# A change to a kernel

A Trainium2 kernel in Tile for eight cores. Each change is traced through the code before it is run; then its result is given, and at the end why.

## The reference

~~~python
import numpy as np
import jax
import jax.numpy as jnp
def _softmax(x, axis=-1):
    return jax.nn.softmax(x, axis=axis)
def _gelu(x):
    return jax.nn.gelu(x, approximate=True)
def _silu(x):
    return jax.nn.silu(x)
def _sigmoid(x):
    return jax.nn.sigmoid(x)
def _layernorm(x, axis=-1, eps=1e-05):
    m = jnp.mean(x, axis=axis, keepdims=True)
    v = jnp.var(x, axis=axis, keepdims=True)
    return (x - m) / jnp.sqrt(v + eps)
def _scatter_add(tgt, idx, src, axis=0):
    return tgt.at[idx].add(src)
def _segment_sum(src, seg, n):
    return jax.ops.segment_sum(src, seg, n)
kernel_name = 'mk_flamingo_gated_d1_seqx_r4_959515'
def setup_float32(seed: int=0):
    np.random.seed(seed)
    _w = jnp.asarray
    def _rec_inputs():
        import jax
        import jax.numpy as jnp
        _rk = jax.random.key(0)
        x = 7.22e-05 + 1 * jax.random.normal(jax.random.fold_in(_rk, 1), (4, 512, 512), jnp.float32)
        _lenS = 512 - jax.random.randint(jax.random.fold_in(_rk, 7), (4,), 0, max(1, 512 // 4) + 1, jnp.int32)
        _lenS2 = 512 - jax.random.randint(jax.random.fold_in(_rk, 8), (4,), 0, max(1, 512 // 4) + 1, jnp.int32)
        _ctx_1024P = jax.random.normal(jax.random.fold_in(_rk, 11), (4, 16, 256), jnp.float32)
        _ctx_1024c = jax.random.dirichlet(jax.random.fold_in(_rk, 511), 0.3 * jnp.ones((16,), jnp.float32), (4, 512))
        _ctx_1024t = jnp.einsum('bsk,bkd->bsd', _ctx_1024c, _ctx_1024P)
        _ctx_1024t = _ctx_1024t * jax.lax.rsqrt(jnp.mean(jnp.square(_ctx_1024t)) + 1e-12) * 0.953939
        ctx_1024 = 2.81802e-05 + 1.00001 * (_ctx_1024t + 0.3 * jax.random.normal(jax.random.fold_in(_rk, 611), (4, 512, 256), jnp.float32))
        _g = jax.random.normal(jax.random.fold_in(_rk, 9001), (2, 1), jnp.float32)
        _g = jnp.sign(_g) * jnp.maximum(jnp.abs(_g), 1.0) + (_g == 0) * 1.0
        g_xattn = _g[0]
        g_ffn = _g[1]
        return (x, ctx_1024, g_xattn, g_ffn)
    x, ctx_1024, g_xattn, g_ffn = _rec_inputs()
    def _L0_xattn_setup():
        import jax, jax.numpy as jnp
        import numpy as np
        key = jax.random.key(0)
        ks = jax.random.split(key, 6)
        B, L, N, C, D = (8, 128, 512, 256, 128)
        return {'teacher_logits': jax.random.normal(ks[0], (B, L, N), dtype=jnp.float32), 'teacher_features': jax.random.normal(ks[1], (B, N, C), dtype=jnp.float32), 'Wq': jax.random.normal(ks[2], (D, C), dtype=jnp.float32) * (1.0 / np.sqrt(C)), 'bq': jnp.zeros((D,), dtype=jnp.float32), 'Wk': jax.random.normal(ks[3], (D, C), dtype=jnp.float32) * (1.0 / np.sqrt(C)), 'bk': jnp.zeros((D,), dtype=jnp.float32)}
    _L0_xattn_all = _L0_xattn_setup()
    _L0_xattn_in = {k: v for k, v in _L0_xattn_all.items() if k in ('Wq', 'bq', 'Wk', 'bk')}
    del _L0_xattn_all
    def _L0_ffn_setup():
        import jax, jax.numpy as jnp
        import numpy as np
        B, S, H, I, E, NS, TOPK = (2, 256, 512, 352, 8, 1, 2)
        SCALE = 1.0
        key = jax.random.key(0)
        ks = jax.random.split(key, 8)
        init = lambda k, shp: jax.random.normal(k, shp, dtype=jnp.float32) * 0.02
        return dict(x=jax.random.normal(ks[0], (B, S, H), dtype=jnp.float32), router_w=init(ks[1], (E, H)), shared_gate=init(ks[2], (I, H)), shared_up=init(ks[3], (I, H)), shared_down=init(ks[4], (H, I)), w_gate=init(ks[5], (E, I, H)), w_up=init(ks[6], (E, I, H)), w_down=init(ks[7], (E, H, I)))
    _L0_ffn_all = _L0_ffn_setup()
    _L0_ffn_in = {k: v for k, v in _L0_ffn_all.items() if k in ('router_w', 'shared_gate', 'shared_up', 'shared_down', 'w_gate', 'w_up', 'w_down')}
    del _L0_ffn_all
    return {'x': x, 'ctx_1024': ctx_1024, 'g_xattn': g_xattn, 'g_ffn': g_ffn, 'L0_xattn_Wq': _L0_xattn_in['Wq'], 'L0_xattn_bq': _L0_xattn_in['bq'], 'L0_xattn_Wk': _L0_xattn_in['Wk'], 'L0_xattn_bk': _L0_xattn_in['bk'], 'L0_ffn_router_w': _L0_ffn_in['router_w'], 'L0_ffn_shared_gate': _L0_ffn_in['shared_gate'], 'L0_ffn_shared_up': _L0_ffn_in['shared_up'], 'L0_ffn_shared_down': _L0_ffn_in['shared_down'], 'L0_ffn_w_gate': _L0_ffn_in['w_gate'], 'L0_ffn_w_up': _L0_ffn_in['w_up'], 'L0_ffn_w_down': _L0_ffn_in['w_down']}
def reference_float32(x, ctx_1024, g_xattn, g_ffn, L0_xattn_Wq, L0_xattn_bq, L0_xattn_Wk, L0_xattn_bk, L0_ffn_router_w, L0_ffn_shared_gate, L0_ffn_shared_up, L0_ffn_shared_down, L0_ffn_w_gate, L0_ffn_w_up, L0_ffn_w_down):
    import jax
    import jax.numpy as jnp
    def _L0_xattn_ref(teacher_logits, teacher_features, Wq, bq, Wk, bk):
        import jax, jax.numpy as jnp
        import numpy as np
        query = jnp.einsum('bnc,dc->bnd', teacher_features, Wq) + bq
        key = jnp.einsum('bnc,dc->bnd', teacher_features, Wk) + bk
        energy = jnp.einsum('bnd,bmd->bnm', query, key)
        attention = jax.nn.softmax(energy, axis=-1)
        x_m = jnp.einsum('bln,bmn->blm', teacher_logits, attention)
        return x_m
    def _L0_ffn_ref(x, router_w, shared_gate, shared_up, shared_down, w_gate, w_up, w_down):
        import jax, jax.numpy as jnp
        import numpy as np
        B, S, H, I, E, NS, TOPK = (2, 256, 512, 352, 8, 1, 2)
        SCALE = 1.0
        Bs, Ss, Hs = x.shape
        flat = x.reshape(-1, Hs)
        N = flat.shape[0]
        g = flat @ shared_gate.T
        u = flat @ shared_up.T
        shared_out = jax.nn.sigmoid(g) * u @ shared_down.T
        logits = flat @ router_w.T
        weights = jax.nn.softmax(logits, axis=-1)
        top_w, top_idx = jax.lax.top_k(weights, TOPK)
        top_w = top_w * SCALE
        comb = jnp.zeros_like(weights).at[jnp.arange(N)[:, None], top_idx].add(top_w)
        xb = flat.astype(jnp.bfloat16)
        wg = w_gate.astype(jnp.bfloat16)
        wu = w_up.astype(jnp.bfloat16)
        wd = w_down.astype(jnp.bfloat16)
        ge = jnp.einsum('nh,eih->nei', xb, wg)
        ue = jnp.einsum('nh,eih->nei', xb, wu)
        he = jax.nn.sigmoid(ge) * ue
        de = jnp.einsum('nei,ehi->neh', he, wd)
        routed = (comb.astype(jnp.bfloat16)[:, :, None] * de).astype(jnp.float32).sum(axis=1)
        return x + shared_out.reshape(Bs, Ss, Hs) + routed.reshape(Bs, Ss, Hs)
    x = x + jnp.tanh(g_xattn[0]) * _L0_xattn_ref(_layernorm(x, axis=-1), ctx_1024, L0_xattn_Wq, L0_xattn_bq, L0_xattn_Wk, L0_xattn_bk)
    x = x + jnp.tanh(g_ffn[0]) * _L0_ffn_ref(_layernorm(x, axis=-1), L0_ffn_router_w, L0_ffn_shared_gate, L0_ffn_shared_up, L0_ffn_shared_down, L0_ffn_w_gate, L0_ffn_w_up, L0_ffn_w_down)
    return x
_drawn_inputs = setup_float32
def setup_float32(seed=0):
    import zlib
    import numpy as np
    out = dict(_drawn_inputs(seed))
    spreads = {'L0_xattn_bq': (0.0, 0.1), 'L0_xattn_bk': (0.0, 0.8)}
    factors = {'L0_ffn_w_gate': 3.101}
    for name, (base, spread) in spreads.items():
        noise = np.random.default_rng([zlib.crc32(name.encode()), seed]).standard_normal(out[name].shape)
        drawn = base * np.exp(spread * noise) if base else spread * noise
        out[name] = jnp.asarray(drawn.astype(out[name].dtype))
    for name, factor in factors.items():
        out[name] = (out[name] * factor).astype(out[name].dtype)
    return out
def setup_inputs():
    return {k: jnp.asarray(v).astype(jnp.bfloat16) for k, v in setup_float32(0).items()}
def reference(**inputs):
    out = reference_float32(**{k: v.astype(jnp.float32) for k, v in inputs.items()})
    return jax.tree.map(lambda v: v.astype(jnp.bfloat16), out)
~~~

## The kernel

This version passes the check below.

~~~python
import numpy as np
import ml_dtypes
import concourse.bass as bass
from concourse import mybir
from concourse.replica_groups import get_cc_xor_peer_info
BF = mybir.dt.bfloat16
F32 = mybir.dt.float32
I32 = mybir.dt.int32
ALU = mybir.AluOpType
ACTF = mybir.ActivationFunctionType
AX = mybir.AxisListType
ENG = mybir.EngineType
C = 56
P = 64
E = 8
PAIR = ("core_a", "core_b")
WIN = (0, 128, 224)
def input_shard_spec():
    return {
        "x": (PAIR, "hbm", None),
        "ctx_1024": (PAIR, None, None),
        "L0_ffn_w_gate": ("hbm", None, None),
        "L0_ffn_w_up": ("hbm", None, None),
        "L0_ffn_w_down": ("hbm", None, None),
    }
def kernel(tc, ins, outs):
    nc = tc.nc
    out = outs[0]
    consts_np = np.zeros((128, 512), np.float32)
    consts_np[:, 0:128] = np.eye(128)
    consts_np[:, 128:256] = np.triu(np.ones((128, 128)))
    consts_np[:, 256:384] = 1.0
    consts_np[:, 384:512] = 1.0 + np.arange(128)[None, :]
    table = nc.inline_tensor(consts_np.astype(ml_dtypes.bfloat16))
    with (
        tc.sbuf_pool(name="sb", bufs=1) as sb,
        tc.sbuf_pool(name="wk", bufs=4) as wk,
        tc.psum_pool(name="psa", bufs=2) as psa,
        tc.psum_pool(name="ps", bufs=6) as ps,
    ):
        def T(shape, dt, name):
            return sb.tile(shape, dt, name=name)
        def bank(dt=F32):
            return ps.tile([128, 512 if dt == F32 else 1024], dt, tag="B", name="bank")
        def abank():
            return psa.tile([128, 512], F32, tag="A", name="abank")
        cst = T([128, 512], BF, "cst")
        ident, tri, ones, iota = (cst[:, i * 128:(i + 1) * 128] for i in range(4))
        ctxT = T([128, 2, 512], BF, "ctxT")
        wqk = T([128, 2, 256], BF, "wqk")
        xT = T([128, 4, 256], BF, "xT")
        x = T([128, 2, 512], BF, "x")
        rw = T([8, 512], BF, "rw")
        bq = T([128, 1], BF, "bq")
        gg = T([128, 2], BF, "gg")
        sgT = T([128, 4, 352], BF, "sgT")
        suT = T([128, 4, 352], BF, "suT")
        sdT = T([128, 3, 512], BF, "sdT")
        wgA = T([128, 4, 2848], BF, "wgA")
        wuA = T([128, 4, 2848], BF, "wuA")
        wdA = T([128, 4, 3, 1024], BF, "wdA")
        wgT = [wgA[:, c] for c in range(4)]
        wuT = [wuA[:, c] for c in range(4)]
        wdT = [wdA[:, c] for c in range(4)]
        def body(w, c):
            o = 32 * (c % 2)
            return w[c][:, o:o + 2816]
        def gate_up_weights(w, e, k, i):
            c = e // 2
            o = k * 704 + (e % 2) * 352 + i * 128
            return w[c][:, o:o + 128]
        xin = ins["x"][0]
        nc.sync.dma_start_transpose(out=ctxT[:], in_=ins["ctx_1024"][0])
        nc.scalar.dma_start(out=wqk[:, 0, :], in_=ins["L0_xattn_Wq"][:, :])
        nc.scalar.dma_start(out=wqk[:, 1, :], in_=ins["L0_xattn_Wk"][:, :])
        zero = T([128, 512], BF, "zero")
        nc.vector.memset(zero[:], 0.0)
        warm = T([128, 1], F32, "warm")
        nc.vector.memset(warm[:], 0.0)
        nc.scalar.activation(warm[:], warm[:], ACTF.Exp)
        nc.gpsimd.dma_start(out=bq[:], in_=ins["L0_xattn_bq"][:].rearrange("(p o) -> p o", o=1))
        nc.gpsimd.dma_start(out=cst[:], in_=table[:, :])
        own = (nc.gpsimd.partition_id() & 1) * 4
        nc.gpsimd.dma_start(out=rw[0:4, :], in_=ins["L0_ffn_router_w"][bass.ds(own, 4), :])
        nc.gpsimd.dma_start(out=rw[4:8, :], in_=ins["L0_ffn_router_w"][bass.ds(4 - own, 4), :])
        nc.gpsimd.dma_start(out=gg[:, 0:1], in_=ins["g_xattn"][:].partition_broadcast(128))
        nc.gpsimd.dma_start(out=gg[:, 1:2], in_=ins["g_ffn"][:].partition_broadcast(128))
        nc.sync.dma_start(out=x[:], in_=xin.rearrange("(t p) n -> p t n", p=128))
        nc.sync.dma_start_transpose(out=xT[:], in_=xin)
        nc.sync.dma_start_transpose(out=sgT[:], in_=ins["L0_ffn_shared_gate"][:, :])
        nc.sync.dma_start_transpose(out=suT[:], in_=ins["L0_ffn_shared_up"][:, :])
        gate = ins["L0_ffn_w_gate"].rearrange("e i h -> (e i) h")
        up = ins["L0_ffn_w_up"].rearrange("e i h -> (e i) h")
        down = ins["L0_ffn_w_down"].rearrange("e h i -> (e h) i")
        def rows384(m, a, b, shift):
            w = m[a:b, :]
            return bass.AP(tensor=w.tensor, offset=w.offset - shift, ap=[w.ap[0], [1, 384]])
        sdown = ins["L0_ffn_shared_down"]
        nc.sync.dma_start_transpose(out=sdT[:, 0:2, :], in_=sdown[:, 0:256])
        nc.sync.dma_start_transpose(out=sdT[:, 2:3, :], in_=sdown[:, 224:352])
        for c in range(2):
            for w, src in ((wgT, gate), (wuT, up)):
                nc.sync.dma_start_transpose(out=body(w, c).rearrange("p (k r) -> p k r", k=4),
                                            in_=src[c * 704:(c + 1) * 704, :])
            nc.sync.dma_start_transpose(out=wdT[c][:], in_=rows384(down, c * 1024, (c + 1) * 1024, 32 * c))
        for w in (wgT, wuT):
            for c in range(4):
                o = 0 if c % 2 else 2816
                nc.gpsimd.memset(w[c][:, o:o + 32], 0.0)
        nc.gpsimd.remote_dma_hostgen_rebase()
        half = T([128, 2], F32, "half")
        nc.gpsimd.memset(half[:], -0.5)
        he = T([128, E, 3, 2, P], BF, "he")
        nc.gpsimd.memset(he[:, :, :, :, C:P].rearrange("p e w t c -> p (e w t) c"), 0.0)
        SW = T([128, 2, E, P], BF, "SW")
        nc.gpsimd.memset(SW[:, :, :, C:P].rearrange("p t e c -> p (t e) c"), 0.0)
        RG = T([128, 4, 18], BF, "RG")
        nc.gpsimd.memset(RG[:, :, 8:9], 1.0)
        def dummy(n, p):
            for _ in range(n):
                nc.tensor.matmul(p[:], zero[:, 0:128], zero[:], start=True, stop=True)
        pT = T([128, 4, 512], BF, "pT")
        pn = T([128, 4, 512], BF, "pn")
        A = T([128, 2, 256], BF, "A")
        ub = T([128, 2], F32, "ub")
        Bq = T([128, 2, 512], BF, "Bq")
        nws = T([128, E], F32, "nws")
        sx2 = T([128, 2], F32, "sx2")
        tg = T([128, 2], F32, "tg")
        htg = T([128, 1], F32, "htg")
        lx = T([128, 2, 9], F32, "lx")
        x1 = T([128, 2, 512], BF, "x1")
        s1 = T([128, 2], F32, "s1")
        s2 = T([128, 2], F32, "s2")
        S = T([128, 2, E, C], BF, "S")
        xn = T([128, 2, 512], BF, "xn")
        xnT = T([128, 4, 256], BF, "xnT")
        def small(name, n=2):
            return T([128, n], F32, name)
        with tc.manual_schedule(engines={ENG.PE, ENG.DVE, ENG.Activation, ENG.Pool}):
            dz = abank()
            dummy(7, dz)
            pA = [bank(), bank()]
            for ci in range(2):
                nc.tensor.matmul(pA[ci][:, 0:256], wqk[:, 0, ci * 128:(ci + 1) * 128], wqk[:, 1, :],
                                 start=True, stop=True)
            pu_ = bank()
            for cj in range(2):
                nc.tensor.matmul(pu_[:, cj:cj + 1], wqk[:, 1, cj * 128:(cj + 1) * 128], bq[:], start=True, stop=True)
            dummy(1, dz)
            nc.vector.tensor_copy(A[:, 0, :], pA[0][:, 0:256])
            nc.scalar.copy(A[:, 1, :], pA[1][:, 0:256])
            nc.vector.tensor_copy(ub[:], pu_[:, 0:2])
            for hn in range(2):
                p = [bank(), bank()]
                hs = slice(hn * 256, (hn + 1) * 256)
                for cj in range(2):
                    for ci in range(2):
                        nc.tensor.matmul(p[cj][:, 0:256], A[:, ci, cj * 128:(cj + 1) * 128],
                                         ctxT[:, ci, hs], start=ci == 0, stop=ci == 1)
                nc.scalar.activation(Bq[:, 0, hs], p[0][:, 0:256], ACTF.Identity, bias=ub[:, 0:1])
                nc.vector.tensor_scalar(Bq[:, 1, hs], p[1][:, 0:256], ub[:, 1:2], None, ALU.add)
                sq = wk.tile([128, 512], BF, name="sq")
                nc.scalar.activation(sq[:], x[:, hn, :], ACTF.Square, accum_out=sx2[:, hn:hn + 1])
            nc.scalar.activation(tg[:], gg[:], ACTF.Tanh)
            ens = []
            for m in range(4):
                en = bank()
                for cj in range(2):
                    nc.tensor.matmul(en[:], Bq[:, cj, m * 128:(m + 1) * 128], ctxT[:, cj, :],
                                     start=cj == 0, stop=cj == 1)
                ens.append(en)
                if m == 1:
                    prw = bank(BF)
                    for k in range(4):
                        nc.tensor.transpose(prw[:, k * E:(k + 1) * E], rw[0:E, k * 128:(k + 1) * 128],
                                            ident[0:E, 0:E])
            dummy(3, dz)
            nms, pes, sms = {}, {}, {}
            def top(m):
                nms[m] = wk.tile([128, 1], F32, name="nm")
                nc.vector.tensor_reduce(nms[m][:], ens[m][:], AX.X, ALU.max, negate=True)
                pes[m] = wk.tile([128, 512], BF, name="pe")
                sms[m] = wk.tile([128, 1], F32, name="sm")
                nc.scalar.activation(pes[m][:], ens[m][:], ACTF.Exp, bias=nms[m][:], accum_out=sms[m][:])
            xm = [[None, None], [None, None]]
            def cross(m):
                ms = slice(m * 128, (m + 1) * 128)
                for l in range(2):
                    if m % 2 == 0:
                        xm[m // 2][l] = bank()
                    for n in range(4):
                        nc.tensor.matmul(xm[m // 2][l][:, m % 2 * 128:(m % 2 + 1) * 128], xT[:, n, l * 128:(l + 1) * 128], pT[:, n, ms],
                                         start=n == 0, stop=n == 3)
            pts = {}
            rcs = {}
            def inv(m):
                rcs[m] = wk.tile([128, 1], F32, name="rc")
                nc.vector.reciprocal(rcs[m][:], sms[m][:])
            def norm(m, cross0=False):
                nc.vector.tensor_scalar(pn[:, m, :], pes[m][:], rcs[m][:], None, ALU.mult)
                if cross0:
                    cross(0)
                pts[m] = bank(BF)
                for n in range(4):
                    nc.tensor.transpose(pts[m][:, n * 128:(n + 1) * 128], pn[:, m, n * 128:(n + 1) * 128], ident)
            def turn(m, eng):
                src = pts[m][:, 0:512].rearrange("p (n m) -> p n m", m=128)
                eng(pT[:, :, m * 128:(m + 1) * 128], src)
            mean1, q1, ve, rs, sa = small("mean1"), small("q1"), small("ve"), small("rs"), small("sa")
            top(0)
            nc.vector.tensor_copy(RG[:, :, 0:E], prw[:, 0:4 * E].rearrange("p (k e) -> p k e", k=4))
            top(1)
            pws = bank()
            for k in range(4):
                nc.tensor.matmul(pws[:, 0:E], ones, RG[:, k, 0:E], start=k == 0, stop=k == 3)
            for l in range(2):
                for n in range(4):
                    nc.tensor.matmul(pws[:, 8 + l * 9:17 + l * 9], xT[:, n, l * 128:(l + 1) * 128], RG[:, n, 0:9],
                                     start=n == 0, stop=n == 3)
            dummy(2, dz)
            inv(0)
            top(2)
            norm(0)
            top(3)
            inv(1)
            nc.vector.tensor_copy(lx[:].rearrange("p t e -> p (t e)"), pws[:, 8:26])
            nc.vector.tensor_scalar(nws[:], pws[:, 0:E], -1.0 / 512, None, ALU.mult)
            nc.vector.tensor_scalar(mean1[:], lx[:, :, 8], 1.0 / 512, None, ALU.mult)
            dummy(1, dz)
            norm(1)
            inv(2)
            turn(0, nc.vector.tensor_copy)
            norm(2, cross0=True)
            nc.vector.tensor_tensor(q1[:], mean1[:], mean1[:], ALU.mult)
            turn(1, nc.scalar.copy)
            inv(3)
            nc.vector.tensor_scalar(q1[:], q1[:], -1e-5, None, ALU.add)
            norm(3)
            nc.vector.scalar_tensor_tensor(ve[:], sx2[:], 1.0 / 512, q1[:], ALU.mult, ALU.subtract)
            nc.gpsimd.tensor_tensor(rs[:], ve[:], half[:], ALU.pow)
            turn(2, nc.vector.tensor_copy)
            turn(3, nc.scalar.copy)
            cross(1)
            nc.vector.tensor_scalar(sa[:], rs[:], tg[:, 0:1], None, ALU.mult)
            cross(2)
            cross(3)
            pG = bank()
            for n in range(4):
                for m in range(4):
                    nc.tensor.matmul(pG[:, n * 9:(n + 1) * 9], pn[:, m, n * 128:(n + 1) * 128], RG[:, m, 0:9],
                                     start=m == 0, stop=m == 3)
            s1p, s2p = small("s1p", 4), small("s2p", 4)
            def residual(h, l):
                hs = slice(h * 256, (h + 1) * 256)
                i = h * 2 + l
                nc.vector.scalar_tensor_tensor(x1[:, l, hs], xm[h][l][:, 0:256], sa[:, l:l + 1], x[:, l, hs], ALU.mult,
                                               ALU.add, accum_out=s1p[:, i:i + 1])
                sq = wk.tile([128, 256], BF, name="sq2")
                nc.scalar.activation(sq[:], x1[:, l, hs], ACTF.Square, accum_out=s2p[:, i:i + 1])
            residual(0, 0)
            residual(0, 1)
            residual(1, 0)
            nc.vector.tensor_copy(RG[:, :, 9:18], pG[:, 0:36].rearrange("p (n e) -> p n e", n=4))
            residual(1, 1)
            plg = bank()
            for l in range(2):
                for n in range(4):
                    nc.tensor.matmul(plg[:, l * 9:(l + 1) * 9], xT[:, n, l * 128:(l + 1) * 128], RG[:, n, 9:18],
                                     start=n == 0, stop=n == 3)
            dmy = bank()
            dummy(4, dmy)
            lt = T([128, 2, 9], F32, "lt")
            lg = T([128, 2, E], F32, "lg")
            mx = T([128, 2, E], F32, "mx")
            mask = T([128, 2, E], BF, "mask")
            slot = T([128, 2, E], BF, "slot")
            mean, m2, var, r2 = small("mean"), small("m2"), small("var"), small("r2")
            def logit(l):
                nc.vector.scalar_tensor_tensor(lt[:, l, :], plg[:, l * 9:l * 9 + 9], sa[:, l:l + 1], lx[:, l, :],
                                               ALU.mult, ALU.add)
            def centre(l):
                nc.vector.scalar_tensor_tensor(lg[:, l, :], nws[:], lt[:, l, 8:9], lt[:, l, 0:8], ALU.mult, ALU.add)
            nc.vector.tensor_scalar(s2[:], s2p[:, 0:2], 512e-5, 1.0 / 512, ALU.add, ALU.mult)
            nc.vector.tensor_tensor(s1[:], s1p[:, 0:2], s1p[:, 2:4], ALU.add)
            logit(0)
            nc.vector.scalar_tensor_tensor(m2[:], s1[:], -1.0 / 512 / 512, s1[:], ALU.mult, ALU.mult)
            logit(1)
            nc.vector.tensor_tensor(s2[:], s2[:], m2[:], ALU.add)
            centre(0)
            nc.vector.scalar_tensor_tensor(var[:], s2p[:, 2:4], 1.0 / 512, s2[:], ALU.mult, ALU.add)
            nc.gpsimd.tensor_tensor(r2[:], var[:], half[:], ALU.pow)
            nc.vector.tensor_scalar(mean[:], s1[:], 1.0 / 512, None, ALU.mult)
            centre(1)
            for l in range(2):
                nc.vector.max(mx[:, l, :], lg[:, l, :])
            nc.vector.tensor_tensor(mask[:], lg[:], mx[:, :, 1:2].broadcast_to((128, 2, E)), ALU.is_ge)
            mk = mask[:].rearrange("p t e -> p (t e)")
            pps = bank()
            nc.tensor.matmul(pps[:, 0:2 * E], tri, mk, start=True, stop=True)
            nc.tensor.matmul(pps[:, 2 * E:4 * E], ones, mk, start=True, stop=True)
            for l in range(2):
                nc.vector.tensor_scalar(xn[:, l, :], x1[:, l, :], mean[:, l:l + 1], r2[:, l:l + 1],
                                        ALU.subtract, ALU.mult)
            nc.vector.tensor_tensor(slot[:].rearrange("p t e -> p (t e)"), pps[:, 0:2 * E], mk, ALU.mult)
            def spread(t):
                nc.vector.tensor_tensor(S[:, t], iota[:, 0:C].unsqueeze(1).broadcast_to((128, E, C)),
                                        slot[:, t, :].unsqueeze(2).broadcast_to((128, E, C)), ALU.is_equal)
            for l in range(2):
                for kh in range(2):
                    pt = bank(BF)
                    for k in range(2):
                        nc.tensor.transpose(pt[:, k * 128:(k + 1) * 128],
                                            xn[:, l, (kh * 2 + k) * 128:(kh * 2 + k + 1) * 128], ident)
                    src = pt[:, 0:256].rearrange("p (n m) -> p n m", n=2)
                    if kh:
                        nc.vector.tensor_copy(xnT[:, 2:4, l * 128:(l + 1) * 128], src)
                    else:
                        nc.scalar.copy(xnT[:, 0:2, l * 128:(l + 1) * 128], src)
            acc = [abank() for _ in range(2)]
            xg = T([128, 4, E, 2, C], BF, "xg")
            ST = T([128, 2, 4, 128], BF, "ST")
            heS = T([128, 3, 256], BF, "heS")
            des = {}
            def gate_up(e, ts):
                n = C * len(ts)
                pg = bank()
                pu = bank() if len(ts) == 2 else pg
                uo = 0 if len(ts) == 2 else 3 * n
                for p, o, wt in ((pg, 0, wgT), (pu, uo, wuT)):
                    for w in range(3):
                        for k in range(4):
                            nc.tensor.matmul(p[:, o + w * n:o + (w + 1) * n],
                                             gate_up_weights(wt, e, k, w),
                                             xg[:, k, e, ts[0]:ts[-1] + 1, :].rearrange("p t c -> p (t c)"),
                                             start=k == 0, stop=k == 3)
                th = wk.tile([128, 3, len(ts), C], BF, name=f"the{len(ts)}")
                nc.scalar.activation(th[:].rearrange("p w t c -> p (w t c)"), pg[:, 0:3 * n], ACTF.Tanh, scale=0.5)
                if len(ts) == 2:
                    dst = he[:, e, :, :, 0:C].rearrange("p w t c -> p (w t) c")
                else:
                    dst = he[:, e, :, ts[0], 0:C]
                nc.vector.scalar_tensor_tensor(dst, th[:].rearrange("p w t c -> p (w t) c"), 1.0,
                                               pu[:, uo:uo + 3 * n].rearrange("p (v c) -> p v c", c=C),
                                               ALU.add, ALU.mult)
            def down_proj(q, t):
                p = bank()
                for w in range(3):
                    for i in range(2):
                        e = 2 * q + i
                        nc.tensor.matmul(p[i * P:(i + 1) * P, :], he[:, e, w, t, :], wdT[q][:, w, i * 512:(i + 1) * 512],
                                         start=w == 0, stop=w == 2)
                de = wk.tile([128, 512], BF, name="de")
                if q == 3:
                    nc.scalar.copy(de[:, 0:256], p[:, 0:256])
                    nc.vector.tensor_copy(de[:, 256:512], p[:, 256:512])
                elif t and q < 2:
                    nc.vector.tensor_copy(de[:], p[:])
                else:
                    nc.scalar.copy(de[:], p[:])
                des[q, t] = de
            def half_down(h):
                hs = slice(h * 256, (h + 1) * 256)
                p = bank()
                for w in range(3):
                    for i in range(2):
                        nc.tensor.matmul(p[i * P:(i + 1) * P, 0:256], he[:, 6 + i, w, 1, :],
                                         wdT[3][:, w, i * 512 + h * 256:i * 512 + (h + 1) * 256],
                                         start=w == 0, stop=w == 2)
                des[h] = wk.tile([128, 256], BF, name="deh")
                nc.scalar.copy(des[h][:, 0:128], p[:, 0:128])
                nc.vector.tensor_copy(des[h][:, 128:256], p[:, 128:256])
            def half_combine(h):
                nc.tensor.matmul(acc[1][:, h * 256:(h + 1) * 256], ST[:, 1, 3, :], des[h][:], start=False, stop=True,
                                 skip_group_check=True)
            def beyond():
                late = wk.tile([128, E, 2], F32, name="late")
                p = bank()
                nc.vector.tensor_scalar(late[:].rearrange("p e t -> p t e"), slot[:], C + 0.5, htg[:], ALU.is_gt, ALU.mult)
                nc.vector.tensor_tensor(late[:], late[:], comb[:].rearrange("p t e -> p e t"), ALU.mult)
                lates = late[:].rearrange("p (c e) t -> p c (e t)", e=2)
                with tc.For_i(0, 4) as c:
                    lt2 = wk.tile([128, 4], F32, name="lt2")
                    nc.vector.tensor_copy(lt2[:], lates[:, bass.ds(c, 1), :].rearrange("p c e -> p (c e)"))
                    for e in range(2):
                        h2 = wk.tile([128, 3, 256], BF, name="h2")
                        for w in range(3):
                            for o, wt in ((0, wgA), (256, wuA)):
                                for k in range(4):
                                    f = k * 704 + e * 352 + w * 128
                                    nc.tensor.matmul(p[:, o:o + 256],
                                                     wt[:, bass.ds(c, 1), f:f + 128].rearrange("p c f -> p (c f)"),
                                                     xnT[:, k, :], start=k == 0, stop=k == 3)
                            th = wk.tile([128, 256], BF, name="thl")
                            nc.scalar.activation(th[:], p[:, 0:256], ACTF.Tanh, scale=0.5)
                            nc.vector.scalar_tensor_tensor(h2[:, w, :], th[:], 1.0, p[:, 256:512], ALU.add, ALU.mult)
                        for t in range(2):
                            for w in range(3):
                                nc.tensor.matmul(p[:], h2[:, w, t * 128:(t + 1) * 128],
                                                 wdA[:, bass.ds(c, 1), w, e * 512:(e + 1) * 512].rearrange("p c f -> p (c f)"),
                                                 start=w == 0, stop=w == 2)
                            nc.vector.scalar_tensor_tensor(base[:, t, :], p[:], lt2[:, 2 * e + t:2 * e + t + 1], base[:, t, :],
                                                           ALU.mult, ALU.add)
            def combine(q, t):
                nc.tensor.matmul(acc[t][:], ST[:, t, q, :], des[q, t][:], start=False, stop=q == 3, skip_group_check=True)
            part = [T([128, 512], BF, f"part{t}") for t in range(2)]
            def finish(t, lo, hi):
                nc.vector.scalar_tensor_tensor(part[t][:, lo:hi], acc[t][:, lo:hi], htg[:], base[:, t, lo:hi],
                                               ALU.mult, ALU.add)
            if True:
                ex = T([128, 2, E], F32, "ex")
                nbm, es, c1, c2, sh = small("nbm"), small("es"), small("c1"), small("c2"), small("sh")
                comb = T([128, 2, E], BF, "comb")
                base = T([128, 2, 512], F32, "base")
                most = T([128, 1], F32, "most")
                spill = T([128, 1], I32, "spill")
                nc.vector.scalar_tensor_tensor(nbm[:], mx[:, :, 0], -1.0, r2[:], ALU.mult, ALU.mult)
                for l in range(2):
                    nc.scalar.activation(ex[:, l, :], lg[:, l, :], ACTF.Exp, bias=nbm[:, l:l + 1], scale=r2[:, l:l + 1],
                                         accum_out=es[:, l:l + 1])
                nc.gpsimd.memset(sdT[0:32, 2, :], 0.0)
                for w in range(3):
                    p = bank()
                    for lo, hi in ((0, 128), (128, 256)) if w == 0 else ((0, 256),):
                        for gi, wt in ((0, sgT), (1, suT)):
                            for k in range(4):
                                nc.tensor.matmul(p[:, gi * 256 + lo:gi * 256 + hi], wt[:, k, WIN[w]:WIN[w] + 128],
                                                 xnT[:, k, lo:hi], start=k == 0, stop=k == 3)
                    th = wk.tile([128, 256], BF, name="th")
                    nc.scalar.activation(th[:], p[:, 0:256], ACTF.Tanh, scale=0.5)
                    if w == 0:
                        spread(0)
                        nc.vector.reciprocal(es[:], es[:])
                        spread(1)
                        nc.vector.tensor_tensor(comb[:], ex[:], es[:].unsqueeze(2).broadcast_to((128, 2, E)), ALU.mult)
                        for t in range(2):
                            nc.gpsimd.tensor_tensor(SW[:, t, :, 0:C], S[:, t],
                                                    comb[:, t, :].unsqueeze(2).broadcast_to((128, E, C)), ALU.mult)
                    nc.vector.scalar_tensor_tensor(heS[:, w, :], th[:], 1.0, p[:, 256:512], ALU.add, ALU.mult)
                    if w == 1:
                        nc.vector.tensor_reduce(most[:], pps[:, 2 * E:4 * E], AX.X, ALU.max)
                        nc.vector.tensor_scalar(spill[:], most[:], C + 0.5, None, ALU.is_gt)
                        nc.vector.tensor_scalar(c1[:], r2[:], tg[:, 1:2], None, ALU.mult)
                        nc.vector.tensor_tensor(sh[:], mean1[:], sa[:], ALU.mult)
                        nc.vector.tensor_scalar(htg[:], tg[:, 1:2], 0.5, None, ALU.mult)
                        nc.vector.tensor_tensor(c2[:], mean[:], c1[:], ALU.mult)
                        nc.vector.tensor_scalar(c1[:], c1[:], 1.0, None, ALU.add)
                        nc.vector.tensor_tensor(c2[:], c2[:], sh[:], ALU.add)
                        for l in range(2):
                            nc.gpsimd.tensor_scalar(base[:, l, :], x1[:, l, :], c1[:, l:l + 1], c2[:, l:l + 1],
                                                    ALU.mult, ALU.subtract)
                nc.gpsimd.memset(wdT[0][96:128, 2, :], 0.0)
                nc.gpsimd.memset(wdT[1][0:32, 0, :], 0.0)
                for t in range(2):
                    for k in range(4):
                        p = bank()
                        nc.tensor.matmul(p[:, 0:E * C], xn[:, t, k * 128:(k + 1) * 128], S[:, t].rearrange("p e c -> p (e c)"),
                                         start=True, stop=True)
                        src = p[:, 0:E * C].rearrange("p (e c) -> p e c", e=E)
                        if k % 2:
                            nc.scalar.copy(xg[:, k, :, t, :], src)
                        else:
                            nc.vector.tensor_copy(xg[:, k, :, t, :], src)
                for t in range(2):
                    for w in range(3):
                        nc.tensor.matmul(acc[t][:], heS[:, w, t * 128:(t + 1) * 128], sdT[:, w, :], start=w == 0,
                                         stop=False, skip_group_check=True)
                gate_up(0, (0, 1))
                for t in range(2):
                    pt = bank(BF)
                    for q in range(4):
                        nc.tensor.transpose(pt[:, q * 128:(q + 1) * 128],
                                            SW[:, t, 2 * q:2 * q + 2, :].rearrange("p e c -> p (e c)"), ident)
                    src = pt[:, 0:512].rearrange("p (n m) -> p n m", n=4)
                    if t == 0:
                        nc.scalar.copy(ST[:, t], src)
                    else:
                        nc.vector.tensor_copy(ST[:, t], src)
                flag = nc.values_load(spill[0:1, 0:1], engines=(ENG.PE, ENG.DVE, ENG.Activation, ENG.Pool, ENG.SP))
            every = T([128, 8, 2, 512], BF, "every")
            outv = out.rearrange("b (hh t p) n -> t p (b hh) n", p=128, t=2)
            cuts = ((0, 0, 256), (0, 256, 512), (1, 0, 256), (1, 256, 512))
            pieces = [wgT[2], wuT[2], wdT[2], wgT[3], wuT[3], wdT[3]]
            with tc.collective(replica_groups=[list(range(8))], shared_outs=[every[:]] + [p[:] for p in pieces], sems=8) as cc:
                guA, dA, guB, dB = cc.sems[:4]
                for arm in tc.SwitchCoreId([ENG.Pool], n=128):
                    to = get_cc_xor_peer_info(arm.logical, 1)
                    for c, (gu, dn) in enumerate(((guA, dA), (guB, dB))):
                        for sem, dst, src in ((gu, body(wgT, c + 2), body(wgT, c)), (gu, body(wuT, c + 2), body(wuT, c)),
                                              (dn, wdT[c + 2][:], wdT[c][:])):
                            cc.remote_dma(dst, src, remote_sem=sem, pid=to.peer_pid, routing_id=to.peer_routing_id,
                                          dma_engine_mask=to.peer_dma_mask)
                for c, (gu, dn) in enumerate(((guA, dA), (guB, dB))):
                    cc.wait_inc(gu, 32, acquire=[body(wgT, c + 2), body(wuT, c + 2)])
                    cc.wait_inc(dn, 16, acquire=[wdT[c + 2][:]])
                gate_up(1, (0, 1))
                gate_up(2, (0, 1))
                down_proj(0, 0)
                down_proj(0, 1)
                gate_up(3, (0, 1))
                combine(0, 0)
                combine(0, 1)
                with tc.If(flag != 0):
                    beyond()
                down_proj(1, 0)
                down_proj(1, 1)
                gate_up(4, (0, 1))
                combine(1, 0)
                combine(1, 1)
                gate_up(5, (0, 1))
                gate_up(6, (0,))
                gate_up(7, (0,))
                down_proj(2, 0)
                down_proj(3, 0)
                gate_up(6, (1,))
                combine(2, 0)
                combine(3, 0)
                finish(0, 0, 256)
                finish(0, 256, 512)
                gate_up(7, (1,))
                down_proj(2, 1)
                half_down(0)
                half_down(1)
                combine(2, 1)
                half_combine(0)
                finish(1, 0, 256)
                half_combine(1)
                finish(1, 256, 512)
                for arm in tc.SwitchCoreId([ENG.Pool, ENG.SP], n=128):
                    rank = arm.logical % 8
                    root = arm.logical - rank
                    if rank:
                        to = get_cc_xor_peer_info(arm.logical, rank)
                        for sem, (t, lo, hi) in zip(cc.sems[4:], cuts):
                            cc.remote_dma(every[:, rank, t, lo:hi], part[t][:, lo:hi], remote_sem=sem, pid=to.peer_pid,
                                          routing_id=to.peer_routing_id, dma_engine_mask=to.peer_dma_mask)
                    else:
                        total = sum(bin(get_cc_xor_peer_info(root + r, r).peer_dma_mask).count("1") for r in range(1, 8))
                        for sem, (t, lo, hi) in zip(cc.sems[4:], cuts):
                            nc.sync.dma_start(out=outv[t, :, 0, lo:hi], in_=part[t][:, lo:hi])
                            cc.wait_inc(sem, total, acquire=[every[:, 1:8, t, lo:hi]])
                            nc.sync.dma_start(out=outv[t, :, 1:8, lo:hi], in_=every[:, 1:8, t, lo:hi])
~~~

## The check

Each version is built for the chip and then run in the instruction-level simulator with its race detector on. The run must end, and the outputs must be finite and agree with the reference within bounds. A version can fail by a data race, a semaphore race, a deadlock, NaN or inf, wrong values, a read of memory that it has not written, or a refusal by the build. The simulator fills memory that was never written with NaN and refuses most reads of bytes that still belong to an earlier tile. Tile gives a tile its slot at its first write; tiles of one tag take their slots in the order in which the code first writes them, while other ready work may be reordered; a deadlock over slots is found when the kernel is built.

## Change 1, to the kernel above

~~~diff
--- before.py
+++ after.py
@@ -226,23 +226,23 @@
             inv(1)
             nc.vector.tensor_copy(lx[:].rearrange("p t e -> p (t e)"), pws[:, 8:26])
             nc.vector.tensor_scalar(nws[:], pws[:, 0:E], -1.0 / 512, None, ALU.mult)
-            nc.vector.tensor_scalar(mean1[:], lx[:, :, 8], 1.0 / 512, None, ALU.mult)
+            nc.gpsimd.tensor_scalar(ve[:], sx2[:], 1.0 / 512, 1e-5, ALU.mult, ALU.add)
+            nc.gpsimd.tensor_scalar(mean1[:], lx[:, :, 8], 1.0 / 512, None, ALU.mult)
+            nc.gpsimd.tensor_tensor(q1[:], mean1[:], mean1[:], ALU.mult)
+            nc.gpsimd.tensor_tensor(ve[:], ve[:], q1[:], ALU.subtract)
+            nc.gpsimd.tensor_tensor(rs[:], ve[:], half[:], ALU.pow)
+            nc.gpsimd.tensor_scalar(sa[:], rs[:], tg[:, 0:1], None, ALU.mult)
             dummy(1, dz)
             norm(1)
             inv(2)
             turn(0, nc.vector.tensor_copy)
             norm(2, cross0=True)
-            nc.vector.tensor_tensor(q1[:], mean1[:], mean1[:], ALU.mult)
             turn(1, nc.scalar.copy)
             inv(3)
-            nc.vector.tensor_scalar(q1[:], q1[:], -1e-5, None, ALU.add)
             norm(3)
-            nc.vector.scalar_tensor_tensor(ve[:], sx2[:], 1.0 / 512, q1[:], ALU.mult, ALU.subtract)
-            nc.gpsimd.tensor_tensor(rs[:], ve[:], half[:], ALU.pow)
             turn(2, nc.vector.tensor_copy)
             turn(3, nc.scalar.copy)
             cross(1)
-            nc.vector.tensor_scalar(sa[:], rs[:], tg[:, 0:1], None, ALU.mult)
             cross(2)
             cross(3)
             pG = bank()
@@ -258,11 +258,24 @@
                                                ALU.add, accum_out=s1p[:, i:i + 1])
                 sq = wk.tile([128, 256], BF, name="sq2")
                 nc.scalar.activation(sq[:], x1[:, l, hs], ACTF.Square, accum_out=s2p[:, i:i + 1])
+            mean, m2, var, r2 = small("mean"), small("m2"), small("var"), small("r2")
+            def stats(l):
+                o = slice(l, l + 1)
+                hi = slice(2 + l, 3 + l)
+                nc.gpsimd.tensor_scalar(m2[:, o], s2p[:, o], 1.0 / 512, 1e-5, ALU.mult, ALU.add)
+                nc.gpsimd.tensor_tensor(s1[:, o], s1p[:, o], s1p[:, hi], ALU.add)
+                nc.gpsimd.tensor_scalar(mean[:, o], s1[:, o], 1.0 / 512, None, ALU.mult)
+                nc.gpsimd.tensor_tensor(s2[:, o], mean[:, o], mean[:, o], ALU.mult)
+                nc.gpsimd.tensor_tensor(m2[:, o], m2[:, o], s2[:, o], ALU.subtract)
+                nc.gpsimd.tensor_scalar(var[:, o], s2p[:, hi], 1.0 / 512, m2[:, o], ALU.mult, ALU.add)
+                nc.gpsimd.tensor_tensor(r2[:, o], var[:, o], half[:, o], ALU.pow)
             residual(0, 0)
+            residual(1, 0)
+            stats(0)
             residual(0, 1)
-            residual(1, 0)
             nc.vector.tensor_copy(RG[:, :, 9:18], pG[:, 0:36].rearrange("p (n e) -> p n e", n=4))
             residual(1, 1)
+            stats(1)
             plg = bank()
             for l in range(2):
                 for n in range(4):
@@ -275,38 +288,15 @@
             mx = T([128, 2, E], F32, "mx")
             mask = T([128, 2, E], BF, "mask")
             slot = T([128, 2, E], BF, "slot")
-            mean, m2, var, r2 = small("mean"), small("m2"), small("var"), small("r2")
             def logit(l):
                 nc.vector.scalar_tensor_tensor(lt[:, l, :], plg[:, l * 9:l * 9 + 9], sa[:, l:l + 1], lx[:, l, :],
                                                ALU.mult, ALU.add)
             def centre(l):
                 nc.vector.scalar_tensor_tensor(lg[:, l, :], nws[:], lt[:, l, 8:9], lt[:, l, 0:8], ALU.mult, ALU.add)
-            nc.vector.tensor_scalar(s2[:], s2p[:, 0:2], 512e-5, 1.0 / 512, ALU.add, ALU.mult)
-            nc.vector.tensor_tensor(s1[:], s1p[:, 0:2], s1p[:, 2:4], ALU.add)
-            logit(0)
-            nc.vector.scalar_tensor_tensor(m2[:], s1[:], -1.0 / 512 / 512, s1[:], ALU.mult, ALU.mult)
-            logit(1)
-            nc.vector.tensor_tensor(s2[:], s2[:], m2[:], ALU.add)
-            centre(0)
-            nc.vector.scalar_tensor_tensor(var[:], s2p[:, 2:4], 1.0 / 512, s2[:], ALU.mult, ALU.add)
-            nc.gpsimd.tensor_tensor(r2[:], var[:], half[:], ALU.pow)
-            nc.vector.tensor_scalar(mean[:], s1[:], 1.0 / 512, None, ALU.mult)
-            centre(1)
-            for l in range(2):
-                nc.vector.max(mx[:, l, :], lg[:, l, :])
-            nc.vector.tensor_tensor(mask[:], lg[:], mx[:, :, 1:2].broadcast_to((128, 2, E)), ALU.is_ge)
-            mk = mask[:].rearrange("p t e -> p (t e)")
-            pps = bank()
-            nc.tensor.matmul(pps[:, 0:2 * E], tri, mk, start=True, stop=True)
-            nc.tensor.matmul(pps[:, 2 * E:4 * E], ones, mk, start=True, stop=True)
-            for l in range(2):
+            def centred(l):
                 nc.vector.tensor_scalar(xn[:, l, :], x1[:, l, :], mean[:, l:l + 1], r2[:, l:l + 1],
                                         ALU.subtract, ALU.mult)
-            nc.vector.tensor_tensor(slot[:].rearrange("p t e -> p (t e)"), pps[:, 0:2 * E], mk, ALU.mult)
-            def spread(t):
-                nc.vector.tensor_tensor(S[:, t], iota[:, 0:C].unsqueeze(1).broadcast_to((128, E, C)),
-                                        slot[:, t, :].unsqueeze(2).broadcast_to((128, E, C)), ALU.is_equal)
-            for l in range(2):
+            def turn_xn(l):
                 for kh in range(2):
                     pt = bank(BF)
                     for k in range(2):
@@ -317,6 +307,24 @@
                         nc.vector.tensor_copy(xnT[:, 2:4, l * 128:(l + 1) * 128], src)
                     else:
                         nc.scalar.copy(xnT[:, 0:2, l * 128:(l + 1) * 128], src)
+            logit(0)
+            logit(1)
+            centre(0)
+            centre(1)
+            for l in range(2):
+                nc.vector.max(mx[:, l, :], lg[:, l, :])
+            centred(0)
+            nc.vector.tensor_tensor(mask[:], lg[:], mx[:, :, 1:2].broadcast_to((128, 2, E)), ALU.is_ge)
+            mk = mask[:].rearrange("p t e -> p (t e)")
+            pps = bank()
+            turn_xn(0)
+            nc.tensor.matmul(pps[:, 0:2 * E], tri, mk, start=True, stop=True)
+            nc.tensor.matmul(pps[:, 2 * E:4 * E], ones, mk, start=True, stop=True)
+            centred(1)
+            nc.vector.tensor_tensor(slot[:].rearrange("p t e -> p (t e)"), pps[:, 0:2 * E], mk, ALU.mult)
+            def spread(t):
+                nc.vector.tensor_tensor(S[:, t], iota[:, 0:C].unsqueeze(1).broadcast_to((128, E, C)),
+                                        slot[:, t, :].unsqueeze(2).broadcast_to((128, E, C)), ALU.is_equal)
             acc = [abank() for _ in range(2)]
             xg = T([128, 4, E, 2, C], BF, "xg")
             ST = T([128, 2, 4, 128], BF, "ST")
@@ -414,18 +422,26 @@
                 base = T([128, 2, 512], F32, "base")
                 most = T([128, 1], F32, "most")
                 spill = T([128, 1], I32, "spill")
+                ph = [bank() for _ in range(2)]
+                def shared(w, p, lo, hi):
+                    for gi, wt in ((0, sgT), (1, suT)):
+                        for k in range(4):
+                            nc.tensor.matmul(p[:, gi * 256 + lo:gi * 256 + hi], wt[:, k, WIN[w]:WIN[w] + 128],
+                                             xnT[:, k, lo:hi], start=k == 0, stop=k == 3)
+                shared(0, ph[0], 0, 128)
+                turn_xn(1)
+                shared(1, ph[1], 0, 128)
                 nc.vector.scalar_tensor_tensor(nbm[:], mx[:, :, 0], -1.0, r2[:], ALU.mult, ALU.mult)
                 for l in range(2):
                     nc.scalar.activation(ex[:, l, :], lg[:, l, :], ACTF.Exp, bias=nbm[:, l:l + 1], scale=r2[:, l:l + 1],
                                          accum_out=es[:, l:l + 1])
-                nc.gpsimd.memset(sdT[0:32, 2, :], 0.0)
                 for w in range(3):
-                    p = bank()
-                    for lo, hi in ((0, 128), (128, 256)) if w == 0 else ((0, 256),):
-                        for gi, wt in ((0, sgT), (1, suT)):
-                            for k in range(4):
-                                nc.tensor.matmul(p[:, gi * 256 + lo:gi * 256 + hi], wt[:, k, WIN[w]:WIN[w] + 128],
-                                                 xnT[:, k, lo:hi], start=k == 0, stop=k == 3)
+                    if w < 2:
+                        p = ph[w]
+                        shared(w, p, 128, 256)
+                    else:
+                        p = bank()
+                        shared(w, p, 0, 256)
                     th = wk.tile([128, 256], BF, name="th")
                     nc.scalar.activation(th[:], p[:, 0:256], ACTF.Tanh, scale=0.5)
                     if w == 0:
~~~

### Trace

1. The hunks in order.
 - Hunk 1: `ve`, `mean1`, `q1`, `rs` and `sa` move from VectorE (`rs` was already on GpSimd) to a GpSimd chain after the `lx` and `nws` copies. All are fp32 SBUF `[128,2]`.
 - Hunk 2: `mean, m2, var, r2` are created earlier and `stats(l)` computes them by column on GpSimd. The residual order becomes (0,0), (1,0), (0,1), (1,1).
 - Hunk 3: the old VectorE statistics go. `centred(l)` and `turn_xn(l)` become functions, and `turn_xn(0)` precedes the `pps` matmuls.
 - Hunk 4: the rest of that motion. `centred(1)` follows the `pps` matmuls, and `spread` is defined afterwards.
 - Hunk 5: `ph` takes two tag-B banks, `shared(w, p, lo, hi)` splits windows 0 and 1 by token half, `turn_xn(1)` sits between them, and `nc.gpsimd.memset(sdT[0:32, 2, :], 0.0)` is deleted.

2. Hunk 1, values and writers. The old form was `q1 = mean1^2 - 1e-5`, `ve = sx2/512 - q1`. The new form is `sx2/512 + 1e-5 - mean1^2`, which is equal. `sx2` comes from the two Square activations. `lx` is written by `nc.vector.tensor_copy(lx[:]...` just above. `tg` comes from the Tanh, and `half` from an earlier memset. Every read follows its writer in code.

3. Are these operands legal on GpSimd? The Trainium skill's PSUM page says GpSimd cannot touch PSUM. `sx2`, `lx`, `mean1`, `q1`, `ve`, `rs` and `tg` are all `T(...)` tiles in SBUF; the PSUM source `pws` is still read by VectorE. The retained `base` computation already uses GpSimd `tensor_scalar` with `[128,1]` pointers. The chain writes and rereads `ve` on one engine, but each lane stays in its own partition, and Tile orders accesses to a tile.

4. Hunk 2, indices. `residual(h, l)` writes column `i = h*2 + l`. For l=0 that is columns 0 and 2, and `stats(0)` reads `o`=0:1 and `hi`=2:3 after `residual(0,0)` and `residual(1,0)`. For l=1 it is columns 1 and 3, and `stats(1)` follows `residual(0,1)` and `residual(1,1)`. No unwritten column is read.

5. Hunk 2, values. `m2 = s2p[o]/512 + 1e-5`; `s1` sums both halves; `mean = s1/512`; `s2 = mean^2`; `m2 -= s2`; `var = s2p[hi]/512 + m2`. The old `(s2p + 512e-5)/512` gives the same 1e-5. `s1` and `s2` are allocated near the top as `[128,2]`. The mixed immediate and pointer in `var` uses fp32 `m2[:, o]` of shape `[128,1]`. The two statistics agree with the old ones.

6. Hunks 3 and 4, order. `centred(0)` reads `mean` and `r2` column 0 from `stats(0)`, then writes `xn[:,0]`; `turn_xn(0)` reads it after. `centred(1)` comes before `turn_xn(1)` in hunk 5. The `xg` gather reads both halves of `xn` later still. `slot` is written before `spread(0)`. No engine is asked to wait for something later on its own stream here.

7. Tag-B slots, six. Around cross attention: `pts[1]`, `xm[0][0]`, `xm[0][1]`, `pts[2]` make four; then four `xm` tiles plus `pG` make five. The new residual order only swaps when `xm[0][1]` and `xm[1][0]` free, and `plg` is first written after all four residuals in code. Then `turn_xn(0)` takes two transpose banks and `pps` one, with `plg` finished at `logit(1)`. In hunk 5 the open tiles are `pps`, `ph[0]`, two `pt`, `ph[1]`: five. `pps` ends at `most` in trip w=1, and the w=2 bank is first written after that and after both `pt` copies. At most six slots are needed, and no first write waits on a later reader.

8. Does a second group in `ph[0]` or `ph[1]` disturb the first? `shared(0, ph[0], 0, 128)` closes columns 0:128 and 256:384 with k=0..3. Later `shared(..., 128, 256)` starts new groups on 128:256 and 384:512. A starting matmul clears bits over the bank but not data, as the skill's PSUM page states, and the first groups are already complete. Disjoint columns keep their sums. The early halves read `xnT[:, k, 0:128]`, filled by `turn_xn(0)`; the late ones read 128:256 after `turn_xn(1)`. Trip w=2 reads all 256. This closes.

9. The deleted memset: what did it do? `WIN = (0, 128, 224)` with 128 rows each covers intermediate rows 0..127, 128..255 and 224..351. Rows 224..255 appear twice, in `heS[96:128, 1, :]` and in `heS[0:32, 2, :]`, 32 rows of 352. The down weights match: `sdT[:, 0:2, :]` takes columns 0..255 and `sdT[:, 2:3, :]` takes `sdown[:, 224:352]`, so partitions 0..31 of chunk 2 carry columns 224..255 again.

10. Does another line clear that overlap? The remaining memsets touch the `wgT`/`wuT` edges, `he`, `SW`, `RG`, `half`, `wdT[0][96:128, 2, :]` and `wdT[1][0:32, 0, :]`. None names `sdT`, and no added line in the diff does. `heS[:, w, :]` is written for all 128 partitions at w=2. Then `nc.tensor.matmul(acc[t][:], heS[:, w, ...], sdT[:, w, :], start=w == 0, ...)` sums w=0,1,2 with both copies nonzero, so rows 224..255 count twice. The memory is written, so this is finite and not a stale read.

11. How large is the error? With normalised input of norm about 22.6 and weights of 0.02, gate and up have spread about 0.45. The product with a sigmoid near 0.5 is about 0.23. Thirty-two extra terms times 0.02 give about 0.026 rms per output, against 0.086 for the whole shared branch. The factor `tanh(g_ffn)` is at least 0.76, as `g_ffn` is at least 1 in size, leaving 0.02 or more. If the output is about 2, bf16 rounding is a few thousandths. The error is therefore several times rounding, in every token and column, with peaks near 0.1. The exact bound is not printed.

12. Remaining places. `nbm`, `ex`, `c1`, `sh` and `c2` read `r2`, `mean`, `mean1` and `sa` after their writers, and `comb` and `base` read what these give. Dropping one GpSimd memset removes only its ordering against the `sdT` load; the PE read of `sdT` still depends on the load itself.

13. Weighing. Slots, orders and operands close. The one fault is certain on every schedule: the shared expert counts intermediate rows 224..255 twice, giving finite wrong values. The only doubt is whether the bounds are loose enough to admit an error near one percent of the output. The forecast is wrong values.

Verdict before the run: it gives wrong values (chance of passing: 13 in 100).

### Result

The version gave wrong values.

~~~text
AssertionError: relative error 8.992046e-02 > 2e-2
assert 0.08992046392927698 < 0.02
~~~

## Trying a fix

Steps 9 and 10 found this fault: the deleted `nc.gpsimd.memset(sdT[0:32, 2, :], 0.0)` leaves rows 224..255 counted twice. The message's relative error of 8.992046e-02 against 2e-2 reports finite wrong values. The repair tried here zeroes that overlap before the w=2 matmul into `acc`.

~~~diff
--- before.py
+++ after.py
@@ -436,4 +436,5 @@
                     nc.scalar.activation(ex[:, l, :], lg[:, l, :], ACTF.Exp, bias=nbm[:, l:l + 1], scale=r2[:, l:l + 1],
                                          accum_out=es[:, l:l + 1])
+                nc.gpsimd.memset(sdT[0:32, 2, :], 0.0)
                 for w in range(3):
                     if w < 2:
~~~

With partitions 0..31 of chunk 2 zero, the w=2 product adds only rows 256..351, so each of the 352 rows counts once. The memset returns to its former place, before the `acc` matmuls, and takes no new tile. The risk is a second fault: step 11 put the error near one percent, while the message shows nine. The other arithmetic and the tag-B slots close on rereading, so an unprinted error measure is the likelier explanation of that gap. Chance of passing: 90 in 100.

The patched version passed the check.

The pass confirms that the missing zeros made the failing error: one restored line brought it within the bound. It does not prove each moved hunk alone, and the patched version was not run on a chip. The patch cures the fault. It keeps the GpSimd statistics and the split windows, and gives up only the removal of that memset, which now follows `turn_xn(1)` in the code. Zeroing `heS[0:32, 2, :]` after its write in trip w=2 and before the `acc` matmuls would also do.

## Why change 1 failed

Rows that two windows share must enter the sum once, which this kernel gets by zeroing one copy, a rule that comes from the code: `WIN` and the two `sdT` loads repeat the same 32 rows, and `acc[t]` sums all three windows. Before the change the memset on `sdT[0:32, 2, :]` protected that sum. A chip would be harmed too, because the doubled sum is in the arithmetic, not in any ordering (not run).

The trace in hindsight. The forecast was right, and for the real cause. Steps 9 and 10 decided it, and the run with the memset restored bears them out.

Step 1 puts the call `turn_xn(0)` in hunk 3; that hunk only begins the function, and the call stands in hunk 4. The order it states is right.

Step 10's list "The remaining memsets touch" leaves out `zero` and `warm`; neither is `sdT`, so the finding holds.

Step 11, "leaving 0.02 or more": 0.026 × 0.76 is 0.0198, slightly less.

Step 12, "removes only its ordering": it also removes the zeros, as step 10 shows.

Step 13's open doubt about the bounds is settled by the failure. Its "near one percent of the output" was a rough estimate, and the check's metric is not printed, so it cannot be compared directly with the reported error.

To carry over. When a change deletes a memset over loaded weights, check whether the tile windows overlap: in this kernel a zeroed slice kept the repeated rows from being summed twice.
